# A change to a kernel

A Trainium2 kernel in raw Bass. Each change is traced through the code before it is run; then its result is given, and at the end why.

## The inputs

The reference program's inputs, by name, type and shape:

~~~text
L0_attn_x: float32 [1, 2048, 128]
L0_attn_w_down_q: float32 [64, 128]
L0_attn_w_down_kv: float32 [64, 128]
L0_attn_w_up_q: float32 [1024, 64]
L0_attn_w_up_k: float32 [1024, 64]
L0_attn_w_up_v: float32 [1024, 64]
L0_attn_w_out: float32 [128, 1024]
L0_attn_ln_scale: float32 [128]
L0_attn_ln_bias: float32 [128]
L0_ffn_Wg: float32 [16, 128]
L0_ffn_W1: float32 [16, 128, 128]
L0_ffn_b1: float32 [16, 128]
L0_ffn_W2: float32 [16, 128, 128]
L0_ffn_b2: float32 [16, 128]
L0_ffn_W3: float32 [16, 128, 128]
L0_ffn_b3: float32 [16, 128]
L1_attn_W_dkv: float32 [128, 32]
L1_attn_W_uk: float32 [32, 512]
L1_attn_W_uv: float32 [32, 512]
L1_attn_W_dq: float32 [128, 64]
L1_attn_W_uq: float32 [64, 512]
L1_attn_W_qr: float32 [64, 256]
L1_attn_W_kr: float32 [128, 32]
L1_attn_W_out: float32 [512, 128]
L1_attn_idx_wq: float32 [128, 256]
L1_attn_idx_wk: float32 [128, 64]
L1_attn_idx_w: float32 [4]
L1_attn_raw_delta: float32 [16]
L1_ffn_t_emb: float32 [4, 128]
L1_ffn_sw1: float32 [128, 256]
L1_ffn_sb1: float32 [256]
L1_ffn_sw3: float32 [128, 256]
L1_ffn_sb3: float32 [256]
L1_ffn_sw2: float32 [256, 128]
L1_ffn_sb2: float32 [128]
L1_ffn_w1: float32 [8, 128, 128]
L1_ffn_b1: float32 [8, 128]
L1_ffn_w2: float32 [8, 128, 128]
L1_ffn_b2: float32 [8, 128]
~~~

## The kernel

This version passes the check below. Parts that the changes do not touch are left out, as marked.

~~~python
import math
from contextlib import ExitStack
import numpy as np
import concourse.bass as bass
from concourse import mybir
F32 = mybir.dt.float32
F16 = mybir.dt.float16
BF16 = mybir.dt.bfloat16
U16 = mybir.dt.uint16
U32 = mybir.dt.uint32
ALU = mybir.AluOpType
ACT = mybir.ActivationFunctionType
AX = mybir.AxisListType
P = 128
T = 2048
NT = T // P
D = 128
CH = 512
# ... lines 19 to 30 left out
CKV = 32
# ... lines 32 to 34 left out
NIDX = 4
KTS = 96
LW = 64
FAR = KTS - LW
# ... lines 39 to 44 left out
        self.eng, self.sem, self.n = eng, sem, 0
    def mark(self, ins):
        ins.then_inc(self.sem, 1)
        self.n += 1
# ... lines 49 to 61 left out
def layer_norm(dve, own, src, dst, work, var_ready, std_ready, k, normed=None):
# ... lines 63 to 72 left out
        ins = dve.tensor_scalar(dst[:, i, :], src[:, i, :], mv[:, i, 0:1], rstd[:, i:i + 1], ALU.subtract, ALU.mult)
# ... lines 74 to 82 left out
def allocators(nc, ctx):
    return (lambda n, s, d: ctx.enter_context(nc.sbuf_tensor(n, s, d)),
            lambda n, s, d: ctx.enter_context(nc.psum_tensor(n, s, d)),
            lambda n: ctx.enter_context(nc.semaphore(n)))
# ... lines 87 to 91 left out
        sb, ps, sem = allocators(nc, ctx)
# ... lines 93 to 220 left out
KPAIR = KT0 // 2
STEPS = NCH * KPAIR
ALL = H0 * STEPS
QT = CH // P
# ... lines 225 to 257 left out
def heads(nc, dram, x, keep):
    with ExitStack() as ctx:
        sb, ps, sem = allocators(nc, ctx)
# ... lines 261 to 293 left out
        with nc.Block() as block:
# ... lines 295 to 377 left out
            def _(dve):
                def empty(kind, arg):
# ... lines 380 to 416 left out
                    elif kind == "out":
                        c = arg % NCH
                        dve.wait_ge(x_ready, 1)
                        rows = x[:, QT * c:QT * c + QT, :].rearrange("p t d -> p (t d)")
# ... lines 421 to 445 left out
            def _(pe):
                def fill(kind, arg):
# ... lines 448 to 451 left out
                    if kind == "rope":
                        of, h, c, part = arg
# ... lines 454 to 460 left out
                    elif kind == "v":
                        h, half = arg
# ... lines 463 to 509 left out
                def weigh(n, i):
                    g, h, kt = n // KPAIR, n // STEPS, 2 * (n % KPAIR) + i
# ... lines 512 to 518 left out
                    for t in range(QT):
                        queries = slice(t * P, (t + 1) * P)
                        out = acc[g % 2][:, t * (DH0 + 1):(t + 1) * (DH0 + 1)]
                        pe.matmul(out, probs_hi[:, n % SLOTS, i, queries], high, start=(kt == 0 and t == 0), stop=False,
                                  skip_group_check=True)
                        pe.matmul(out[:, 0:DH0], probs_hi[:, n % SLOTS, i, queries], low, start=False, stop=False,
                                  skip_group_check=True)
# ... lines 526 to 546 left out
def layer0_attention(nc, dram, x, ident):
    with ExitStack() as ctx:
        sb, _, sem = allocators(nc, ctx)
        keep = {"ident": ident, "ident16": sb("ident16", [P, P], F16)}
# ... lines 551 to 568 left out
def add_transposed(dve, pe, x, yT, ident, bank, turned, added):
# ... lines 570 to 577 left out
    def add():
        for c in range(NCH):
            dve.wait_ge(turned, c + 1)
            rows = x[:, 4 * c:4 * c + 4, :].rearrange("p t d -> p (t d)")
# ... lines 582 to 587 left out
DOWN_LAG = 3
def layer0_experts(nc, dram, x, ident, early, early_in):
    with ExitStack() as ctx:
        sb, ps, sem = allocators(nc, ctx)
# ... lines 592 to 616 left out
        work = norm_work(sb, "1")
# ... lines 618 to 640 left out
        with nc.Block() as block:
# ... lines 642 to 660 left out
            def _(act):
# ... lines 662 to 670 left out
                def split(e, m):
# ... lines 672 to 706 left out
            def _(pool):
# ... lines 708 to 712 left out
                def split(e, m):
# ... lines 714 to 729 left out
            def _(dve):
# ... lines 731 to 741 left out
                def mark(mask, n, count):
                    places = iota[:, 0:n].unsqueeze(1).broadcast_to([P, NT, n])
                    for k in range(count):
                        own.link(dve.tensor_tensor(hit[:, :, 0:n] if k else mask, places,
                                                   atf[:, :, k:k + 1].broadcast_to([P, NT, n]), ALU.is_equal))
                        if k:
                            own.link(dve.tensor_tensor(mask, mask, hit[:, :, 0:n], ALU.add))
                def add_bias(c):
                    dve.wait_ge(bias_full, c + 1)
                    dve.wait_ge(down_added, c + 1)
                    rows = x[:, 4 * c:4 * c + 4, :].rearrange("p t d -> p (t d)")
# ... lines 753 to 812 left out
            def _(pe):
# ... lines 814 to 859 left out
                def expert(e, m, ahead):
                    pe.wait_ge(w_lo_ready, e + 1)
                    for c in range(NCH):
# ... lines 863 to 876 left out
                        if not known(n, DOWN_LAG):
                            before = (c - DOWN_LAG) % NCH
# ... lines 879 to 883 left out
KW = CKV + ROPE1
# ... lines 885 to 887 left out
GROUP = 16
NG = P // GROUP
# ... lines 890 to 894 left out
RING = 4
# ... lines 896 to 900 left out
def index_width(t):
    return KTS if t == 0 else t * P + P - LW
def early_weights(early):
    used = 0
    def part(rows, *dims):
# ... lines 906 to 913 left out
def rotate(eng, own, dst, mu, cos, sin, turned, swapped):
    own.mark(eng.tensor_tensor(turned, mu, cos, ALU.mult))
    lo, hi = slice(0, HALF1), slice(HALF1, ROPE1)
    last = lambda ap, cols: ap[(slice(None),) * (ap.ndim - 1) + (cols,)]
# ... lines 918 to 921 left out
def projections1(nc, dram, x, ident, keep):
    with ExitStack() as ctx:
        sb, ps, sem = allocators(nc, ctx)
# ... lines 925 to 933 left out
        cos_k = sb("cos_k", [P, NT, ROPE1], F32)
        sin_k = sb("sin_k", [P, NT, ROPE1], F32)
        xn = u[:].rearrange("p t h r -> p t (h r)")[:, :, 0:D]
        near_key = keep["far"][RING - 1][:, 0:NT, :]
        last_e = e[:, NT - SOFT:].rearrange("p t h r -> p (t h r)")
        first_index = [last_e[:, P * t * (t + 1) // 2:P * t * (t + 1) // 2 + index_width(t)] for t in range(EARLY)]
        widest = index_width(EARLY - 1)
        first_relu = [keep["space"][:, 2 * T - (h + 1) * widest:2 * T - h * widest] for h in range(2)]
        first_relu.append(sb("first_relu", [P, widest], F32))
# ... lines 943 to 948 stand in the diff
        first_full, first_relued, first_scaled, first_summed, flip = (sem("first_" + n) for n in (
            "full", "relued", "scaled", "summed", "flip"))
        far, placeT, place_ready, far_in, angle, angles_in, queries_ready, rows_ready, table_out = (
            keep[n] for n in ("far", "placeT", "place_ready", "far_in", "angle", "angles_in", "queries_ready",
                              "rows_ready", "table_out"))
        (w_in, var, std, own_sem, normed, full, free, abs_ready, e_ready, u_ready, ln_ready,
         near_ready, hi_ready, low_free, mu_ready) = (sem("a1_" + n) for n in (
             "w_in", "var", "std", "own", "normed", "full", "free", "abs_ready", "e_ready",
# ... lines 957 to 963 stand in the diff
        queries = lambda lo, hi: [("q", t) for t in range(lo, hi)]
        jobs = [("wqq", 0), ("nout", 0), ("nout", 1), ("xnT", 0), ("ki", 0), ("qi", 0), ("xnT", 1), ("qi", NCH),
                ("kv", 0), ("qi", 2 * NCH), ("qi", 3 * NCH), ("xnT", 2), ("wall", 0), ("xnT", 3), ("kv", 1), ("ki", 1)]
        jobs += queries(0, 5) + [("ki", 2)] + queries(5, 9) + [("ki", 3)] + queries(9, NT)
        jobs += [("qi", i) for i in later] + [("near", c) for c in range(NCH)]
        by_vector = lambda kind, i: kind in ("ki", "qi")
        free_no = {j: n + 1 for n, j in enumerate(j for j in jobs if not by_vector(*j))}
        low_no = {j: n + 1 for n, j in enumerate(j for j in jobs if by_vector(*j))}
        scores = lambda t: [("score", t, h) for h in range(NIDX)]
        after = {
            ("kv", 0): [("begin", 0)],
            ("qi", 3 * NCH): [("finish", 0)],
            ("xnT", 2): scores(0) + [("rank", 0)],
            ("xnT", 3): scores(1),
            ("kv", 1): [("begin", 1)],
# ... lines 979 to 993 left out
        with nc.Block() as block:
            @block.sync
            def _(sp):
                for dst, src in loads:
                    sp.dma_start(dst[:], dram[src]).then_inc(w_in, 16)
                for k in range(2):
                    for j, n in enumerate(ANGLES):
                        sp.dma_start(angle[k][:, j], dram[n][:, SPIN * k:SPIN * k + SPIN, :]).then_inc(angles_in[k], 16)
                for k in range(2):
                    sp.wait_ge(rows_ready, k + 1)
                    sp.dma_start(keep["table"][k * FIRST_ROWS:(k + 1) * FIRST_ROWS, :].rearrange(
                        "(t p) d -> p t d", p=P), rows[:, of_keys(k), :]).then_inc(table_out[k], 16)
                for k in range(2):
                    sp.wait_ge(table_out[k], 16)
            @block.gpsimd
            def _(pool):
                pool.wait_ge(table_out[0], 16)
                for t, i in gather_list()[:FIRST_GATHERS]:
                    if i == 0:
                        pool.wait_ge(place_ready, t + 1)
                    pool.indirect_dma_start(far[t][:, i, :], None, keep["table"][0:FIRST_ROWS, :],
                                            bass.IndirectOffsetOnAxis(ap=placeT[t][:, i:i + 1], axis=0)
                                            ).then_inc(far_in[t][i // 16], 16)
            @block.scalar
            def _(act):
# ... lines 1019 to 1033 left out
                def drain(n):
                    kind, i = jobs[n]
                    src = bank[n % 4]
# ... lines 1037 to 1055 left out
                for n, job in enumerate(jobs):
                    drain(n)
                    for kind, *which in after.get(job, []):
                        if kind == "begin":
                            k, = which
                            act.wait_ge(free, free_no[("q", SOFT * (k - 1) - 1) if k >= 2 else ("kv", k)])
                            if k == 1 + NT // SOFT:
                                act.wait_ge(place_ready, EARLY)
# ... lines 1064 to 1073 left out
            def _(dve):
# ... lines 1075 to 1077 left out
                def new_keys(k):
                    dve.wait_ge(mu_ready, k + 1)
                    dve.tensor_copy(rows[:, of_keys(k), CKV:], mu_k[:, of_keys(k)]).then_inc(rows_ready, 1)
# ... lines 1081 to 1098 left out
                def first_sum(t, h):
# ... lines 1100 to 1103 left out
                    else:
                        dve.wait_ge(first_summed, (NIDX - 1) * t + h - 1)
                    dve.scalar_tensor_tensor(first_index[t], first_relu[h - 1][:, 0:w], keep["idx_w"][:, h:h + 1],
                                             first_index[t], ALU.mult, ALU.add).then_inc(first_summed, 1)
                def first_rank(t):
# ... lines 1109 to 1115 stand in the diff
                        own.link(dve.max_index(first_place[:, r:r + 8], first_top[:], values))
                        if r + 8 < FAR:
                            own.link(dve.match_replace(values, first_top[:], values, -3.4e38))
                    if t:
                        dve.transpose(placeT[t][:], first_place[:]).then_inc(place_ready, 1)
# ... lines 1121 to 1123 left out
                    for b in range(4):
                        part = slice(P // 2 + 32 * (b // 2), P // 2 + 32 * (b // 2) + 32)
# ... lines 1126 to 1129 left out
                        else:
                            own.wait()
                            ins.then_inc(place_ready, 1)
                for n, (kind, i) in enumerate(jobs):
                    src = bank[n % 4]
# ... lines 1135 to 1139 left out
                    elif kind == "qi":
                        low = qi[DH1:, i // NCH, (i % NCH) * CH:(i % NCH + 1) * CH]
                        dve.wait_ge(hi_ready, low_no[kind, i])
                        dve.tensor_tensor(low, src[DH1:, :], low, ALU.subtract).then_inc(low_free, 1)
# ... lines 1144 to 1169 left out
            def _(pe):
                def fill(n):
                    kind, i = jobs[n]
                    b = bank[n % 4]
                    before = jobs[n - 4] if n >= 4 else None
                    if before in free_no:
                        pe.wait_ge(free, free_no[before])
                    if before in low_no:
                        pe.wait_ge(low_free, low_no[before])
# ... lines 1179 to 1184 left out
                    elif kind == "kv":
                        pe.wait_ge(free, free_no["xnT", 2 * i + 1])
# ... lines 1187 to 1193 left out
                    elif kind == "wall":
                        pe.wait_ge(free, free_no["wqq", 0])
                        ins = mm(b[:], wdqT, wqq.rearrange("p h c -> p (h c)"))
                    elif kind == "q":
                        pe.wait_ge(free, free_no["wall", 0])
                        ins = mm(b[:], xnT[:, i * P:(i + 1) * P], wq_all)
                    elif kind == "ki":
                        pe.wait_ge(free, free_no["xnT", i])
# ... lines 1202 to 1213 left out
                def first_score(t, h):
                    n, w = NIDX * t + h + 1, index_width(t)
                    queries = slice(t * P, (t + 1) * P)
                    if n == 1:
                        pe.wait_ge(low_free, low_no["qi", NCH * (NIDX - 1)])
# ... lines 1219 to 1221 left out
                    pe.matmul(first_bank[n % 2][:, 0:w], qi[0:DH1, h, queries], ki_lo[:, 0:w], start=False, stop=True
                              ).then_inc(first_full, 1)
                for n, job in enumerate(jobs):
                    fill(n)
                    for kind, *which in after.get(job, []):
# ... lines 1227 to 1233 stand in the diff
RANK_SLOTS = NG * (NT - 2) - 3
RANK_OPS = 1 + TOP_OPS
RANK_FIXED = 64
Q_SLOTS = (0, 3, 4, 7)
def index_schedule():
    slots = {}
    steps = []
    for n in range(EARLY, NT + 1):
        idx = [("idx", n, i) for i in range(len(index_chunks(n)) * NIDX)] if n < NT else []
# ... lines 1243 to 1257 left out
def selected_schedule(slot, ranking):
    j = slot - A_SLOT
    group = lambda kind, j: [(kind, j // NG, j % NG)] if 0 <= j < NT * NG else []
    before = [w[1:] for w in ranking.get(slot - 1, []) if w[0] == "idx"]
    t, c, y = j // NG, (j + 1) // NG - 1, (j + 1) // NG - 2
    sums = {2: [("p", c, 0)], 3: [("p", c, 2), ("p", c, 4)], 4: [("ctx", c, 0)], 6: [("p", c, 1), ("p", c, 3)],
            7: [("p", c, 5), ("ctx", c, 1)]}
    work = [("relu", *w) for w in before]
    work += group("score", j - 1)
# ... lines 1267 to 1272 stand in the diff
    work += sums.get((j + 1) % NG, []) if 0 <= c < NT else []
    work += [("sum", *w) for w in before]
    work += ranking.get(slot, [])
    k = (j + 3 + NG) // (NG * SPIN)
# ... lines 1277 to 1282 stand in the diff
SHARED_WEIGHTS = ("sw1", "sw3", "sw2", "sb13", "sb2", "e1_b1", "e1_b2")
def by_class(ap, c):
    return ap[:, c * CH:(c + 1) * CH].rearrange("p (r j) -> p r j", r=E1)
def shared_weights(space):
    used = 2 * T
    def part(*dims):
        nonlocal used
        ap = space[:, used:used + math.prod(dims)]
        used += math.prod(dims)
        return ap if len(dims) == 1 else ap.rearrange("p (a b) -> p a b", a=dims[0])
    return part(HS), part(HS), part(KS, D), part(2, KS), part(1), part(E1), part(TOPK1, E1)
# ... lines 1294 to 1302 stand in the diff
    return [(lo, min(lo + CH, index_width(t))) for lo in range(0, index_width(t), CH)]
def selected_attention(nc, dram, x, ident, keep):
    with ExitStack() as ctx:
        sb, ps, sem = allocators(nc, ctx)
        rows, QN, near, nout, ctxT, qi, ki_hi, ki_lo, mask = (
            keep[n] for n in ("rows", "queries", "near_keys", "nout", "ctxT", "qi", "ki_hi", "ki_lo", "mask"))
        space, ahead = keep["space"], keep["ahead"]
        index = [space[:, i * T:(i + 1) * T] for i in range(2)]
        relu = [space[:, 2 * T + i * CH:2 * T + (i + 1) * CH] for i in range(NIDX - 1)]
        top = sb("a1_top", [P, 8], F32)
        place = sb("place", [P, FAR], U32)
        placeT, far, place_ready, far_in = (keep[n] for n in ("placeT", "far", "place_ready", "far_in"))
        turned = sb("far_turned", [P, 16, ROPE1], F32)
        swapped = sb("far_swapped", [P, 16, ROPE1], F32)
        angle, angles_in, queries_ready = keep["angle"], keep["angles_in"], keep["queries_ready"]
        qT = [sb(f"qT{i}", [2 * KW, 2, 32, 4, H1], F32) for i in range(2)]
# ... lines 1319 to 1324 stand in the diff
        turn = [ps(f"a1_turn{i}", [P, CH], F32) for i in range(2)]
        idx = [ps(f"a1_idx{i}", [P, CH], F32) for i in range(2)]
        ctxp = ps("a1_ctx", [P, CH], F32)[BESIDE, :]
        (idx_full, relu_ready, summed, own_sem, keys_ready, turn_full, turn_free, score_full, first_ready,
         shift_ready, exp_ready, den_ready, normed, ctx_full, ctx_copied) = (sem("a1_" + n) for n in (
# ... lines 1330 to 1344 stand in the diff
                def angles(k):
                    sp.wait_ge(queries_ready, 2 * (k - 1))
# ... lines 1347 to 1358 stand in the diff
                for ap, name in zip(shared_weights(space), SHARED_WEIGHTS):
                    sp.dma_start(ap, dram[name]).then_inc(ahead["shared_in"], 16)
                sp.wait_ge(ahead["shared_in"], len(SHARED_WEIGHTS) * 16)
            @block.gpsimd
            def _(pool):
                for t, i in gather_list()[FIRST_GATHERS:]:
                    m = t % RING
                    if i == 0:
                        pool.wait_ge(place_ready, t + 1)
                        if t >= RING:
                            pool.wait_ge(ctx_full, 2 * (t - RING + 1))
                    pool.indirect_dma_start(far[m][:, i, :], None, keep["table"],
                                            bass.IndirectOffsetOnAxis(ap=placeT[t % PLACES][:, i:i + 1], axis=0)
                                            ).then_inc(far_in[m][i // 16], 16)
            @block.scalar
            def _(act):
                def empty_turn(kind, t, i):
                    n = turn_no[kind, t, i]
                    src = turn[n % 2]
                    act.wait_ge(turn_full, n)
                    if kind == "q":
                        if t >= 2:
                            act.wait_ge(score_full, (t - 1) * NG)
                        half = slice(4 * (i % 2), 4 * (i % 2) + 4)
                        ins = act.activation(qT[t % 2][0:KW, 1 - i // 2, :, :, half].rearrange("k i a h -> k h a i"),
                                             src[0:KW, :].rearrange("k (h a i) -> k h a i", h=4, a=4), ACT.Copy)
                    elif kind == "far":
# ... lines 1386 to 1391 stand in the diff
                        ins = act.activation(probsT[:, i // 2, HALF * (i % 2):HALF * (i % 2) + HALF, :],
                                             src[:].rearrange("p (g l) -> p g l", g=HALF), ACT.Copy)
                    ins.then_inc(turn_free, 1)
                def normed_ahead(part):
                    if part == 0:
                        act.wait_ge(ahead["var"], 1)
                        act.activation(ahead["norm"][3][:], ahead["norm"][2][:], ACT.Sqrt).then_inc(ahead["std"], 1)
                    elif part >= 3:
                        c = part - 3
                        act.wait_ge(ahead["full"], c + 1)
                        if c == 0:
# ... lines 1403 to 1408 stand in the diff
                    elif kind == "ahead":
                        normed_ahead(t)
                    elif kind == "relu":
                        n = idx_no["idx", t, i]
                        lo, hi = index_chunks(t)[i // NIDX]
                        act.wait_ge(idx_full, n)
                        h, values = i % NIDX, index[t % 2][:, lo:hi]
                        if h and n > NIDX:
                            act.wait_ge(summed, sums_done(n - NIDX))
                        elif h == 0 and t >= 2 and i == 0:
                            act.wait_ge(place_ready, t - 1)
# ... lines 1420 to 1425 left out
                    elif kind == "exp":
                        n = t * NG + i
                        act.wait_ge(shift_ready, n + 1)
                        if t >= 1 and i % HALF == 0:
                            act.wait_ge(turn_full, turn_no["p", t - 1, 4 + i // HALF])
                        act.activation(probs[:, i, :], score[n % 3][:, 0:SC], ACT.Exp, bias=biggest[:, i:i + 1],
                                       accum_out=den[:, i:i + 1]).then_inc(exp_ready, 1)
                    elif kind == "norm":
                        row = probs[:, i, :]
                        act.wait_ge(den_ready, t * NG + i + 1)
                        act.activation(row, row, ACT.Copy, scale=den[:, i:i + 1]).then_inc(normed, 1)
                    elif kind == "ctx":
                        act.wait_ge(ctx_full, 2 * t + i + 1)
                        if t >= 1:
                            act.wait_ge(turn_full, turn_no["y", t - 1, 0])
                        half = ctxT.rearrange("c h (a i) -> c i a h", a=4)[:, 16 * i:16 * i + 16]
# ... lines 1442 to 1446 left out
            def _(dve):
                own = Order(dve, own_sem)
                def rank(t, i):
                    w = index_width(t)
                    values = index[t % 2][:, 0:w]
# ... lines 1452 to 1459 stand in the diff
                    elif i % 3 == 2:
                        own.wait()
                        own.mark(dve.max_index(place[:, r:r + 8], top[:], values))
                    elif r + 8 < FAR:
                        own.wait()
# ... lines 1465 to 1475 stand in the diff
                        kind, t, i = rotations[n - 1]
                        if kind == "keys":
                            dve.wait_ge(keys_ready, keys_no(t, i))
                        else:
                            dve.wait_ge(queries_ready, 2 * t + 2)
                def normed_ahead(part):
# ... lines 1482 to 1495 left out
                    elif part == 1:
                        inverse_root(dve, own, work, ahead["var"], ahead["std"], 0)
                    elif part >= 2 and part < 2 + AHEAD:
                        dve.wait_ge(place_ready, NT)
                        for n in range(4 * (part - 2), 4 * (part - 2) + 4):
# ... lines 1501 to 1509 stand in the diff
                        n = idx_no["idx", t, i]
                        h = i % NIDX
                        lo, hi = index_chunks(t)[i // NIDX]
                        values = index[t % 2][:, lo:hi]
# ... lines 1514 to 1516 left out
                        if h == 1:
                            dve.wait_ge(first_ready, (n - 1) // NIDX + 1)
                        else:
                            dve.wait_ge(summed, sums_done(n - 1))
                        dve.scalar_tensor_tensor(values, relu[h - 1][:, 0:hi - lo], keep["idx_w"][:, h:h + 1], values,
# ... lines 1522 to 1528 stand in the diff
                        rotate(dve, own, part, part, every(keep["cos_far"]), every(keep["sin_far"]), turned[:],
                               swapped[:]).then_inc(keys_ready, 1)
                    elif kind == "spin":
                        tiles = slice(SPIN * t, SPIN * t + SPIN)
# ... lines 1533 to 1543 left out
                    elif kind == "max":
                        n = t * NG + i
                        dve.wait_ge(score_full, n + 1)
                        if t >= 1:
                            dve.wait_ge(exp_ready, n - NG + 1)
                        dve.tensor_reduce(biggest[:, i:i + 1], score[n % 3][:, 0:SC], AX.X, ALU.max, negate=True
                                          ).then_inc(shift_ready, 1)
                    elif kind == "y":
                        n = turn_no[kind, t, i]
                        dve.wait_ge(turn_full, n)
                        dve.tensor_tensor(x[:, t, :], x[:, t, :], turn[n % 2][:, 0:P], ALU.add).then_inc(y_added, 1)
                    elif kind == "den":
                        dve.wait_ge(exp_ready, t * NG + i + 1)
# ... lines 1557 to 1562 stand in the diff
                    before = order[n - 3] if n > 2 else None
                    if before and before[0] == "y":
# ... lines 1565 to 1570 stand in the diff
                        pe.wait_ge(keys_ready, keys_no(t, i // 2))
                    if kind == "p":
                        pe.wait_ge(normed, t * NG + HALF * (i % 2 + 1))
                    if kind == "y":
# ... lines 1575 to 1591 left out
                    ins.then_inc(turn_full, 1)
                def scores(t, g):
                    n = t * NG + g
                    b = score[n % 3]
                    pe.wait_ge(turn_free, max(free_no["q", t, 3], free_no["far", t, g // 2]))
# ... lines 1597 to 1606 left out
                    for j in range(4):
                        i = 4 * g + j
                        half = slice(KW * (i % 2), KW * (i % 2) + KW)
# ... lines 1610 to 1613 left out
                def sums(t, c):
                    pe.wait_ge(turn_free, free_no["p", t, 4 + c])
# ... lines 1616 to 1623 left out
                    for i in range(16 * c, 16 * c + 16):
                        cols = slice((i % 4) * 32, (i % 4 + 1) * 32)
                        ins = pe.matmul(ctxp[:, (i % 16) * 32:(i % 16 + 1) * 32], far[t % RING][:, i % gathers(t), 0:CKV],
                                        probsT[:, 2, i // 4, cols], start=False, stop=(i % 16 == 15),
                                        skip_group_check=True)
                    ins.then_inc(ctx_full, 1)
                def turn_ahead(c):
# ... lines 1631 to 1633 left out
                    else:
                        pe.wait_ge(relu_ready, len(idx_no))
# ... lines 1636 to 1639 left out
                for kind, t, i in schedule:
# ... lines 1641 to 1648 left out
                    elif kind == "idx":
# ... lines 1650 to 1657 left out
                        pe.matmul(out, qi[0:DH1, h, queries], ki_lo[:, lo:hi], start=False, stop=True
                                  ).then_inc(idx_full, 1)
def layer1_attention(nc, dram, x, ident, space, early_in, ahead):
    with ExitStack() as ctx:
        sb, _, sem = allocators(nc, ctx)
        near_keys = sb("near_keys", [P, P + T], F32)
        beside = lambda n: near_keys[BESIDE, n * H1 * D:(n + 1) * H1 * D].rearrange("c (h d) -> c h d", h=H1)
        keep = {
# ... lines 1666 to 1668 left out
            "rows": sb("rows", [P, NT, KW], F32),
            "queries": sb("queries", [P, NT, H1, QW], F32),
            "near_keys": near_keys[0:KW, :],
            "nout": beside(0),
            "ctxT": beside(1),
            "qi": sb("qi", [P, NIDX, T], F16),
# ... lines 1675 to 1681 stand in the diff
            "cos_far": sb("cos_far", [P, ROPE1], F32),
            "sin_far": sb("sin_far", [P, ROPE1], F32),
            "far": [sb(f"far{i}", [P, 32, KW], F32) for i in range(RING)],
            "placeT": [sb(f"placeT{i}", [P, FAR], U32) for i in range(PLACES)],
            "far_in": [[sem(f"far_in{i}{half}") for half in range(2)] for i in range(RING)],
            "place_ready": sem("a1_place_ready"),
            "rows_ready": sem("rows_ready"),
            "table_out": [sem(f"table_out{i}") for i in range(2)],
            "angle": [sb(f"angle{i}", [P, 4, SPIN, ROPE1], F32) for i in range(2)],
            "angles_in": [sem(f"angles_in{i}") for i in range(2)],
            "queries_ready": sem("queries_ready"),
# ... lines 1693 to 1699 left out
CLASS = T // E1
KS = HS // P
# ... lines 1702 to 1705 left out
def layer1_experts(nc, dram, x, ident, space, ahead):
    with ExitStack() as ctx:
        sb, ps, sem = allocators(nc, ctx)
# ... lines 1709 to 1716 left out
        part = [sb(f"e1_part{i}", [P, CLASS], F32) for i in range(2)]
        work = ahead["norm"]
# ... lines 1719 to 1722 left out
        (w_in, var, std, own_sem, normed, xnT_full, xnT_ready, up_full, act_ready, hid_ready, hid_used,
         down_read, y_ready, y_turned, out_ready, out_done) = (
             sem("e1_" + n) for n in (
# ... lines 1726 to 1728 left out
        loads = [(w1, "e1_w1"), (w2, "e1_w2")]
        SHARED = NCH * KS
        ROUTED = E1 * TOPK1
        with nc.Block() as block:
            @block.sync
            def _(sp):
                for dst, src in loads:
                    sp.dma_start(dst[:], dram[src]).then_inc(w_in, 16)
                rows = dram["out"].rearrange("(t p) d -> p t d", p=P)
# ... lines 1738 to 1803 left out
            def _(pe):
# ... lines 1805 to 1809 left out
                def rise(n):
                    if n >= 2:
                        pe.wait_ge(act_ready, n - 1)
                    if n < SHARED:
# ... lines 1814 to 1816 left out
                        cols, half = slice(c * CH, (c + 1) * CH), slice(k * P, (k + 1) * P)
# ... lines 1818 to 1824 left out
                def fall(n):
                    if n < SHARED:
                        out, k, last = n // KS, n % KS, KS - 1
                        pe.wait_ge(hid_ready, n + 1)
                        w, width = sw2[:, k, :], CH
                    else:
                        r, k = (n - SHARED) // TOPK1, (n - SHARED) % TOPK1
                        out, last = NCH + r, TOPK1 - 1
# ... lines 1833 to 1839 left out
                for n in range(SHARED + ROUTED):
# ... lines 1841 to 1844 left out
                    if n == SHARED:
                        pe.wait_ge(w_in, len(loads) * 16)
# ... lines 1847 to 1852 left out
def build(nc, dram):
    with ExitStack() as ctx:
        sb, _, sem = allocators(nc, ctx)
# ... lines 1856 to 1858 left out
        space, early_in = sb("space", [P, 2 * T + 3 * CH], F32), sem("early_in")
        layer0_experts(nc, dram, x, ident, space, early_in)
        ahead = {n: sem("ahead_" + n) for n in ("shared_in", "var", "std", "normed", "full", "copied")}
# ... lines 1862 to 1864 left out
def tables():
# ... lines 1866 to 1875 left out
    place = np.arange(T)
# ... lines 1877 to 1881 left out
        for part, table in zip(("cos_", "sin_"), turn(steps, scale)):
# ... lines 1883 to 1891 left out
    s = np.arange(WIN)[None, None, :] - P
    gathered = np.broadcast_to(np.arange(P)[None, None, :] // FAR == quarter[:, None, None], (P, NG, P))
    first_gathered = (l >= LW) & (np.arange(P)[None, None, :] // FAR == (l - LW) // 16)
    first = np.where(l < LW, (s >= 0) & (s < KTS), (s > l - LW) & (s <= l))
    rest = (s > l - LW) & (s <= l)
# ... lines 1897 to 1902 stand in the diff
    even_odd = np.concatenate([np.arange(0, DH0, 2), np.arange(1, DH0, 2)])
    odd_even = np.concatenate([np.arange(1, DH0, 2), np.arange(0, DH0, 2)])
    twice = lambda w, axis: np.concatenate([w, w], axis)
# ... lines 1906 to 1908 left out
    m = {
# ... lines 1910 to 1934 left out
        "idx_w": np.tile(a["L1_attn_idx_w"], (P, 1)),
# ... lines 1936 to 1947 left out
def kernel(**inputs):
# ... lines 1949 to 1951 left out
    arrays, dram = {}, {}
    host = layouts({k: np.asarray(v) for k, v in inputs.items()})
    host.update(tables())
    for name, a in host.items():
        a = np.ascontiguousarray(a)
# ... lines 1957 to 1962 stand in the diff
    return r.results[0]["out_0"].reshape(1, T, D)
~~~

## The check

Each version is built for the chip and then run in the instruction-level simulator with its race detector on. The run must end, and the outputs must be finite and agree with the reference within bounds. A version can fail by a data race, a semaphore race, a deadlock, NaN or inf, wrong values, a read of memory that it has not written, or a refusal by the build. The simulator fills memory that was never written with NaN and refuses most reads of bytes that still belong to an earlier tile.

## Change 1, to the kernel above

~~~diff
--- before.py
+++ after.py
@@ -943,6 +943,7 @@
         first_top = sb("first_top", [P, 8], F32)
         first_place = sb("first_place", [P, FAR], U32)
         flipped = sb("first_flipped", [P, FAR], U32)
+        cap0 = sb("cap0", [P, KTS], F32)
         work = norm_work(sb, "2")
         bank = [ps(f"a1_bank{i}", [P, CH], F32) for i in range(4)]
         first_bank = [ps(f"first_bank{i}", [P, CH], F32) for i in range(2)]
@@ -957,7 +958,7 @@
              "u_ready", "ln_ready", "near_ready", "hi_ready", "low_free", "mu_ready"))
         rows, QN, near, nout, qi, ki_hi, ki_lo = (
             keep[n] for n in ("rows", "queries", "near_keys", "nout", "qi", "ki_hi", "ki_lo"))
-        loads = [(keep["idx_w"], "idx_w"), (keep["cap0"], "cap0"), (keep["cap"], "cap"), (cos_k, "cos_k"), (sin_k, "sin_k"),
+        loads = [(keep["idx_w"], "idx_w"), (cap0, "cap0"), (keep["cap"], "cap"), (cos_k, "cos_k"), (sin_k, "sin_k"),
                  (keep["mask"], "mask_first"), (keep["unit"], "unit"), (keep["cos_far"], "cos_far"),
                  (keep["sin_far"], "sin_far")]
         later = [i for i in range(NIDX * NCH) if i % NCH]
@@ -1109,7 +1110,7 @@
                     values = first_index[t]
                     dve.wait_ge(w_in, len(loads) * 16)
                     dve.wait_ge(first_summed, (NIDX - 1) * (t + 1))
-                    last, cap = (values, keep["cap0"]) if t == 0 else (values[:, index_width(t) - P:], keep["cap"])
+                    last, cap = (values, cap0) if t == 0 else (values[:, index_width(t) - P:], keep["cap"])
                     own.link(dve.tensor_tensor(last, last, cap[:], ALU.min))
                     for r in range(0, FAR, 8):
                         own.link(dve.max(first_top[:], values))
@@ -1227,7 +1228,12 @@
                         if kind == "score":
                             first_score(*which)
 NPAIR = NG // 2
-PLACES = 6
+PLACES = 5
+MADE = (3, 5, 7)
+MADE_AT = 1 - NG
+PER = 4
+MAKES = FAR // PER
+SPLIT = MADE[-1] + 1
 A_SLOT = 2
 AHEAD = NCH - 1
 AHEAD_SLOT = NG * (NT - 2) + A_SLOT
@@ -1267,6 +1273,8 @@
     work += [("q", 0, i) for i in range(4)] if j == 0 else []
     work += [("y", y, 0)] if (j + 1) % NG == 0 and 0 <= y < NT else []
     work += [("far", t, j % NG // 2)] if j % 2 == 0 and 0 <= t < NT else []
+    made = j - 1 - MADE_AT
+    work += [("make", made // NG, made % NG)] if made // NG in MADE else []
     work += group("max", j - 2) + group("exp", j - 3)
     work += [("q", t + 1, Q_SLOTS.index(j % NG))] if j % NG in Q_SLOTS and 0 <= t < NT - 1 else []
     work += group("den", j - 4) + group("norm", j - 5)
@@ -1277,6 +1285,8 @@
     work += [("spin", k, 0)] if (j + 3 + NG) % (NG * SPIN) == 0 and 0 < k < NT // SPIN else []
     part = slot - AHEAD_SLOT
     work += [("ahead", part, 0)] if 0 <= part < 3 + AHEAD else []
+    t = (j - MADE_AT) // NG
+    work += [("hot", t, (j - MADE_AT) % NG)] if t in MADE else []
     ahead = j + 2
     work += [("keys", ahead // NG, ahead % NG // HALF)] if ahead % HALF == 0 and 0 <= ahead < NT * NG and ahead != HALF else []
     return work
@@ -1294,9 +1304,9 @@
 def gathers(t):
     return 32 if t else 16
 def gather_list():
-    return [(t, i) for t in range(NT) for i in range(gathers(t))]
+    return [(t, i) for t in range(NT) if t not in MADE for i in range(gathers(t))]
 def landed(t, half):
-    return 256 * (t // RING + (0 if t % RING == 0 and half else 1))
+    return 256 * sum(s not in MADE and s + half > 0 for s in range(t % RING, t + 1, RING))
 def keys_no(t, half):
     return 2 * t + half if t else 1
 def index_chunks(t):
@@ -1319,6 +1329,9 @@
         farT = sb("farT", [2 * KW, 2, 4, P], F32)
         probs = sb("a1_probs", [P, NG, SC], F32)
         probsT = sb("a1_probsT", [P, 3, NG, P], F32)
+        split = sb("keys_split", [P, SPLIT, 2 * KW], F16)
+        key_id = sb("key_id", [P, SPLIT], F32)
+        placeB = QN[:, 0:3].rearrange("p t h c -> p (t h c)").bitcast(F16)[:, 0:FAR * P]
         biggest = sb("biggest", [P, NG], F32)
         den = sb("a1_den", [P, NG], F32)
         score = [ps(f"a1_score{i}", [P, CH], F32) for i in range(3)]
@@ -1330,15 +1343,32 @@
              "idx_full", "relu_ready", "summed", "own2", "keys_ready", "turn_full", "turn_free",
              "score_full", "first_ready", "shift_ready", "exp_ready", "den_ready", "normed_p", "ctx_full", "ctx_copied"))
         mask_in, y_added, q_copied = (sem(n) for n in ("mask_in", "y_added", "q_copied"))
+        key_id_in, high_ready, split_ready, place_out, placeB_in, hot_ready, hot_used = (sem("a1_" + n) for n in (
+            "key_id_in", "high_ready", "split_ready", "place_out", "placeB_in", "hot_ready", "hot_used"))
         sums_done = lambda n: n - (n + NIDX - 1) // NIDX
         ranking = index_schedule()
         schedule = [w for slot in range(A_SLOT + (NT + 1) * NG) for w in selected_schedule(slot, ranking)]
-        TURNS = ("q", "far", "p", "y")
+        TURNS = ("q", "far", "make", "p", "y")
         order = [w for w in schedule if w[0] in TURNS]
         turn_no = {w: n + 1 for n, w in enumerate(order)}
         free_no = {w: n + 1 for n, w in enumerate(w for w in order if w[0] != "y")}
         idx_no = {w: n + 1 for n, w in enumerate(w for w in schedule if w[0] == "idx")}
         rotations = [w for w in schedule if w[0] in ("keys", "spin")]
+        hots = [(t, k, kt) for t in MADE for k in range(MAKES) for kt in range(t + 1)]
+        hot_no = {h: n + 1 for n, h in enumerate(hots)}
+        inner_no = {h: n + 1 for n, h in enumerate(h for h in hots if h[2] < h[0])}
+        def places16(t):
+            return placeT[t % PLACES][:].bitcast(F16)[:, 0:FAR]
+        def ring_of(t):
+            return NIDX * (2 if t > MADE[0] else 1)
+        def hot_tile(t, k, kt):
+            e = (k * (t + 1) + kt) % ring_of(t)
+            return qi[:, e % NIDX, (e // NIDX) * CH:(e // NIDX + 1) * CH]
+        def wait_used(eng, t, k, kt):
+            if kt < t:
+                eng.wait_ge(hot_used, inner_no[t, k, kt])
+            else:
+                eng.wait_ge(turn_full, turn_no["make", t, k])
         with nc.Block() as block:
             @block.sync
             def _(sp):
@@ -1347,12 +1377,27 @@
                     for j, n in enumerate(ANGLES):
                         sp.dma_start(angle[k % 2][:, j], dram[n][:, SPIN * k:SPIN * k + SPIN, :]
                                      ).then_inc(angles_in[k % 2], 16)
+                def spread_places(t):
+                    n = MADE.index(t)
+                    sp.wait_ge(place_ready, t + 1)
+                    for b in range(P // 32):
+                        sp.dma_start(dram["places"][n].rearrange("(i b r) -> b i r", i=32, b=P // 32)[b],
+                                     places16(t)[32 * b:32 * b + 32, :]).then_inc(place_out, 16)
+                    sp.wait_ge(place_out, (n + 1) * (P // 32) * 16)
+                    if n == 0:
+                        sp.wait_ge(turn_free, free_no["q", 2, 3])
+                    else:
+                        sp.wait_ge(hot_ready, hot_no[MADE[n - 1], MAKES - 1, MADE[n - 1]])
+                    sp.dma_start(placeB, dram["places"][n:n + 1].broadcast_to([P, FAR * P])).then_inc(placeB_in, 16)
+                sp.dma_start(key_id[:], dram["key_id"]).then_inc(key_id_in, 16)
                 for t in range(NT):
                     if t == 2:
                         sp.wait_ge(score_full, NG)
                         sp.dma_start(mask[:], dram["mask"]).then_inc(mask_in, 16)
                     sp.wait_ge(turn_free, free_no["q", t, 1])
                     sp.dma_start(qT[t % 2][KW:2 * KW, 1], qT[t % 2][0:KW, 1]).then_inc(q_copied, 16)
+                    if t + 1 in MADE:
+                        spread_places(t + 1)
                     if t % SPIN and 2 + t // SPIN < NT // SPIN:
                         angles(2 + t // SPIN)
                 sp.wait_ge(summed, sums_done(len(idx_no)))
@@ -1386,6 +1431,12 @@
                         if NPAIR * t + i >= 2:
                             act.wait_ge(score_full, 2 * (NPAIR * t + i - 1))
                         ins = act.activation(farT[:, i % 2, :, :], src[:].rearrange("k (i l) -> k i l", i=4), ACT.Copy)
+                    elif kind == "make":
+                        if i == 0:
+                            if t >= RING:
+                                act.wait_ge(ctx_full, 2 * (t - RING + 1))
+                        ins = act.activation(far[t % RING][:, PER * i:PER * i + PER, :],
+                                             src[:, 0:PER * KW].rearrange("p (i k) -> p i k", i=PER), ACT.Copy)
                     elif kind == "p":
                         if t >= 1:
                             act.wait_ge(ctx_full, 2 * (t - 1) + i % 2 + 1)
@@ -1403,6 +1454,7 @@
                             act.wait_ge(place_ready, NT)
                         act.activation(by_class(index[1], c), idx[c % 2][:].rearrange("p (j r) -> p r j", r=E1), ACT.Copy
                                        ).then_inc(ahead["copied"], 1)
+                act.activation(split[:, :, 0:KW], rows[:, 0:SPLIT, :], ACT.Copy).then_inc(high_ready, 1)
                 for kind, t, i in schedule:
                     if kind in TURNS and kind != "y":
                         empty_turn(kind, t, i)
@@ -1452,8 +1504,8 @@
                     r = 8 * ((i - 1) // 3)
                     if i == 0:
                         dve.wait_ge(summed, sums_done(idx_no["idx", t, len(index_chunks(t)) * NIDX - 1]))
-                        cols, cap = (slice(0, w), keep["cap0"]) if t == 0 else (slice(w - P, w), keep["cap"])
-                        own.mark(dve.tensor_tensor(values[:, cols], values[:, cols], cap[:], ALU.min))
+                        last = values[:, w - P:w]
+                        own.mark(dve.tensor_tensor(last, last, keep["cap"][:], ALU.min))
                     elif i % 3 == 1:
                         own.wait()
                         own.mark(dve.max(top[:], values))
@@ -1465,11 +1517,16 @@
                         own.mark(dve.match_replace(values, top[:], values, -3.4e38))
                     else:
                         own.wait()
-                        if t >= PLACES:
-                            before = t - PLACES
+                        before = t - PLACES
+                        if before in MADE:
+                            dve.wait_ge(place_out, (MADE.index(before) + 1) * (P // 32) * 16)
+                        elif before >= 0:
                             for half in range(2):
                                 dve.wait_ge(far_in[before % RING][half], landed(before, half))
-                        dve.transpose(placeT[t % PLACES][:], place[:]).then_inc(place_ready, 1)
+                        if t in MADE:
+                            dve.tensor_copy(places16(t), place[:]).then_inc(place_ready, 1)
+                        else:
+                            dve.transpose(placeT[t % PLACES][:], place[:]).then_inc(place_ready, 1)
                 def rotated_before(unit):
                     n = rotations.index(unit)
                     if n:
@@ -1501,9 +1558,27 @@
                             ins = dve.tensor_scalar(index[0][:, n * D:(n + 1) * D], x[:, n, :], mv[:, n, 0:1],
                                                     rstd[:, n:n + 1], ALU.subtract, ALU.mult)
                         ins.then_inc(ahead["normed"], 1)
+                def hot(t, k):
+                    if k == 0:
+                        dve.wait_ge(placeB_in, 16 * (MADE.index(t) + 1))
+                        dve.wait_ge(idx_full, idx_no["idx", ring_of(t) - 1, len(index_chunks(ring_of(t) - 1)) * NIDX - 1])
+                    for kt in range(t + 1):
+                        o = hots.index((t, k, kt)) - hots.index((t, 0, 0))
+                        if o >= ring_of(t):
+                            wait_used(dve, *hots[hots.index((t, k, kt)) - ring_of(t)])
+                        elif k == 0 and kt == 0 and t > MADE[0]:
+                            wait_used(dve, *hots[hots.index((t, 0, 0)) - 1])
+                        dve.tensor_scalar(hot_tile(t, k, kt), placeB[:, k * CH:(k + 1) * CH], key_id[:, kt:kt + 1], None,
+                                          ALU.is_equal).then_inc(hot_ready, 1)
+                dve.wait_ge(high_ready, 1)
+                dve.wait_ge(key_id_in, 16)
+                dve.tensor_tensor(split[:, :, KW:], rows[:, 0:SPLIT, :], split[:, :, 0:KW], ALU.subtract
+                                  ).then_inc(split_ready, 1)
                 for kind, t, i in schedule:
                     if kind == "ahead":
                         normed_ahead(t)
+                    elif kind == "hot":
+                        hot(t, i)
                     elif kind == "rank":
                         rank(t, i)
                     elif kind == "sum":
@@ -1522,7 +1597,10 @@
                                                  ALU.mult, ALU.add).then_inc(summed, 1)
                     elif kind == "keys":
                         m = t % RING
-                        dve.wait_ge(far_in[m][i], landed(t, i))
+                        if t in MADE:
+                            dve.wait_ge(turn_free, free_no["make", t, MAKES // 2 * (i + 1) - 1])
+                        else:
+                            dve.wait_ge(far_in[m][i], landed(t, i))
                         every = lambda ap: ap[:].unsqueeze(1).broadcast_to([P, 16, ROPE1])
                         part = far[m][:, 16 * i:16 * i + 16, CKV:]
                         rotated_before((kind, t, i))
@@ -1557,6 +1635,19 @@
                         dve.reciprocal(den[:, i:i + 1], den[:, i:i + 1]).then_inc(den_ready, 1)
             @block.tensor
             def _(pe):
+                def make_keys(b, t, k):
+                    if k == 0:
+                        pe.wait_ge(split_ready, 1)
+                    for kt in range(t + 1):
+                        pe.wait_ge(hot_ready, hot_no[t, k, kt])
+                        for part in range(2):
+                            for i in range(PER):
+                                ins = pe.matmul(b[:, i * KW:(i + 1) * KW], hot_tile(t, k, kt)[:, i * P:(i + 1) * P],
+                                                split[:, kt, part * KW:(part + 1) * KW], start=(kt + part + i == 0),
+                                                stop=(kt == t and part == 1), skip_group_check=True)
+                        if kt < t:
+                            ins.then_inc(hot_used, 1)
+                    return ins
                 def fill_turn(kind, t, i):
                     n = turn_no[kind, t, i]
                     b = turn[n % 2]
@@ -1565,6 +1656,9 @@
                         pe.wait_ge(y_added, before[1] + 1)
                     elif before:
                         pe.wait_ge(turn_free, free_no[before])
+                    if kind == "make":
+                        make_keys(b, t, i).then_inc(turn_full, 1)
+                        return
                     if kind == "q" and i == 0:
                         pe.wait_ge(queries_ready, 2 * (t // SPIN) + 2)
                     if kind == "far" and i % 2 == 0:
@@ -1675,7 +1769,6 @@
             "ki_hi": sb("ki_hi", [P, T], F16),
             "ki_lo": sb("ki_lo", [DH1, T], F16),
             "idx_w": sb("idx_w", [P, NIDX], F32),
-            "cap0": sb("cap0", [P, KTS], F32),
             "cap": sb("cap", [P, P], F32),
             "mask": sb("mask", [P, NG, SC], U16),
             "unit": sb("unit", [P, P], U16),
@@ -1897,6 +1990,7 @@
     for name, keep in (("mask_first", [first, first_gathered]), ("mask", [rest, gathered])):
         t[name] = bfloat16(np.where(np.concatenate(keep, 2), 0.0, -1e30))
     t["unit"] = bfloat16(np.eye(P))
+    t["key_id"] = (P * np.arange(SPLIT)[None, :] + np.arange(P)[:, None]).astype(f32)
     t["iota"] = np.tile(np.arange(E0, dtype=f32), (P, 1))
     return t
 def layouts(a):
@@ -1957,6 +2051,7 @@
         arrays["in_" + name] = a
         dram[name] = nc.dram_tensor("in_" + name, a.shape, mybir.dt.from_np(a.dtype), kind="ExternalInput").ap()
     dram["out"] = nc.dram_tensor("out_0", (T, D), F32, kind="ExternalOutput").ap()
+    dram["places"] = nc.dram_tensor("places", (len(MADE), FAR * P), F16, kind="Internal").ap()
     dram["key_table"] = nc.dram_tensor("key_table", (T, KW), F32, kind="Internal").ap()
     build(nc, dram)
     r = run(nc, [arrays], core_ids=[0])
~~~

### Trace

1. The diff in order.
 - `cap0` moves from `keep` to a local `sb` in `projections1`; its load and its `first_rank` use follow.
 - `PLACES` goes 6 to 5; `MADE = (3, 5, 7)`, `MADE_AT = 1 - NG`, `PER = 4`, `MAKES = 8`, `SPLIT = 8` are added.
 - The schedule gains `make` and `hot`.
 - `gather_list` and `landed` skip MADE tiles.
 - New SBUF: `split`, `key_id`; `placeB` aliases `QN`; hot tiles alias `qi`.
 - Seven semaphores are added, and `make` joins TURNS.
 - sync gains `spread_places`; scalar drains `make` and writes the high halves; vector gains the f16 place copy, `hot` and the split; tensor gains `make_keys`.
 - Host: `key_id`, and DRAM `places`.

2. Constants. P=128, NG = 128//16 = 8, since GROUP is 16. So MADE_AT = -7. FAR = 32, KTS = 96, KW = CKV+ROPE1 = 32+ROPE1. CH = 512 = PER*P, so one hot tile holds four gather columns for 128 partitions. FAR*P = 4096 f16 = 8192 bytes; `placeB` takes QN[:, 0:3], so 3*H1*QW*4 bytes must be at least 8192. qT has shape [2*KW, 2, 32, 4, H1], and `half` slices of four up to 8 give H1 = 8; QW must be at least 86. The q turn is KW = 32+ROPE1 rows from a source that the left-out lines size. `x` `d` is 128 wide; QW is not printed. Line 1575 on transposes QN. `placeB` would be refused if QW were small; the deciding definition is left out.

3. Does `rank` at t reach a full-width cap without `cap0`? `index_schedule` runs n from EARLY, so t=0 is handled only in `first_rank`, where width 96 uses local `cap0`. For t>=EARLY≥1, `values[:, w-P:w]` equals the old slice. The load remains in `loads`, and its count is unchanged at nine. Closed by `for n in range(EARLY, NT + 1)`.

4. Which tiles are ranked early? EARLY is not printed as a number. `first_rank(t)` still transposes the U32 `first_place` into `placeT[t]`, for 0<t<EARLY. If EARLY > 3, tile 3 would be transposed while `spread_places(3)` reads f16 from it. `first_index` sits inside last_e; `act.wait_ge(place_ready, EARLY)` and `scores(0)`, `scores(1)` appear, with the `after` entries up to `("kv", 1)` shown. `index` reuse waits `t >= 2 and i == 0: place_ready, t-1`, consistent with a small EARLY. `hot` waits on `idx_no["idx", ring_of(t)-1, ...]`: for t=3 that needs key ("idx", 3, ...), since ring_of = NIDX = 4; so EARLY ≤ 3. A KeyError is avoided only then, which suits a value of 2 or 3.

5. Hot tiles on `qi`. ring_of(3)=4: e in 0..3 gives `qi[:, e, 0:512]`, query tiles 0..3. The wait on idx of tile 3's last job ensures the PE has read those queries. ring_of(5)=8: e 4..7 gives columns 512:1024, tiles 4..7; wait idx 7's last. Are those idx matmuls done early enough? idx runs ahead by about two tiles: RANK_SLOTS = NG*(NT-2)-3 spreads the ranking, so tile n's ranking is complete before attention t=n-2 or so.
 Hot for t starts at j = MADE_AT + NG*t = 8t-7, slot 8t-5 with A_SLOT 2. For t=5 that is slot 35, and needs idx of tile 7 (index_width(7) = 960, so two chunks, eight jobs). The PE performs idx in its own schedule order. If idx 7 lies at a later slot than PE waits that depend on hot 5, there is a cycle. `make` for t=5 starts at j=8*5-6=34, slot 36.

6. Where does idx 7 fall? The rankings cover EARLY..15 in RANK_SLOTS = 109 slots. If slots are proportional to work (`RANK_OPS = 1 + TOP_OPS`, `RANK_FIXED = 64`, index width), the early tiles are narrower and take fewer slots. TOP_OPS for FAR 32 is about 11 or 12. Cost per tile is about RANK_FIXED*ops + width*ops: widths 192 to 1984 for t=1..15 (64 + 128t). With EARLY=3 the sum over 3..15 of 128+128t is 128*(13+117)=16640; through tile 6 it is 128*(4+18)=2816, a fraction 0.17, slot 18 or so; through tile 7, 0.23, slot 25. With EARLY=2 the fractions are 3200/17024=0.19 and 0.25, slots 20 and 27. The idx of n+1 goes with ranking n in this arrangement. Both are before slot 35. Tile 3 idx is before slot 19 likewise; ranking 3 ends near slot 3. For t=7, slot 51, the same tile 7 suffices. Order holds if the left-out schedule weights by width.

7. Does `spread_places(t)` arrive in time? It is issued by sync at loop trip t-1, after `turn_free` of ("q", t-1, 1). q of tile 2 is scheduled at j in {8+0,3,4,7}: i=1 at j=11, slot 13. Sync then waits `place_ready` 4, writes DRAM, then for n=0 waits `free_no["q", 2, 3]`, j=15, slot 17. Hot(3,0) is at j=17. The hot needs placeB; scalar drains q 2,3 at slot 17, before vector's slot 19 hot. No cycle. For t=5: sync trip 4, q(4,1) at j=27, slot 29; waits hot 3's last, slot 26. Hot 5 at 35. Closed.

8. `placeB` over QN tiles 0..2: all q for tile 2 are drained after `free_no["q",2,3]`, which follows PE reads. Does the spin touch QN tiles 0..2? `spin` t covers SPIN tiles from SPIN*t, and the q of a tile waits on `queries_ready` for its spin, so the spins of tiles 0..2 are done before q of tile 2 is drained. Rewriting by n=1 follows the last hot(3) by `hot_ready`. The later broadcast is ordered.

9. DRAM layout. place16 rows: partition p=32b+i? `tensor_copy(places16, place)` leaves queries on partitions and r on columns; destination `(i b r)` writes index i*128+b*32+r. For partition 32b+i, this is column i*128 + (b*32+r). The old `dve.transpose` works on 32x32 blocks: placeT[32b+r, i] = place[32b+i, r]. So gather i on partition 32b+r has key place[32b+i, r], matching exactly. placeB[:, k*512 + i*128 + p] holds that for PER gathers. Good. The u32 to f16 value is at most 2048, but the max for t=7 is 960-ish, exact.

10. Index to key: key_id[p, kt] = 128kt+p; the matmul contracts over p, output partition is column p, key row split. `kt` runs to t, index_width(7)=960 <1024. SPLIT=8. `rows` is [P, NT, KW] with table written "(t p) d", matching. `index_width(3)=448`. Fine. f16 high plus f16 low gives about 22 bits.

11. PSUM start: `start=(kt+part+i==0)` clears the bank's bits once; later columns overwrite then accumulate, as the Trainium skill's PSUM page states for disjoint columns. 4*KW ≤ 512. `hot_tile` is f16 stationary with 128 columns. Legal.

12. Hot ring. t=3, k: e=(4k+kt)%4; 4 tiles per k. Hot(3,1,0) waits `wait_used(3,0,0)`, inner 1. o=7 waits kt=3: `turn_full` of make(3,0), at slot 20. Vector at hot(3,1), slot 20; PE make(3,0) at slot 20 as well, made index j-1-MADE_AT: slot 20 has j=18, made=24, t=3, 0. PE must reach it: previous items in PE slot 20 are scores j-1 and far, which need vector work of slots ≤19. In vector's slot-20 order, max, den and sums precede hot. PE ordering before make: score(j-1), `q`, `y`, `far`. far at slot 20 needs keys from slot earlier. Turn banks: make waits for the turn two before, drained by scalar. Closed. For t=5, 6 tiles per k, ring 8: o=8 waits tile 0 of make k=0. The first of t=5 waits make(3,7), overwritten ones complete. For t=7, 8 per ring, e restarts at 0 with only the last hot of 5 waited for; PE in-order completion closes it.

13. `far[t % RING]`: tile 3 goes to far[3], which aliases `near_key` earlier in `projections1`; that block ends first. Tile 7 waits `ctx_full` 2*(7-4+1)=8. Tile 5 waits 4. Pool for t=4 waits `place_ready` 5, not affected by far order. `landed(7, .)` skips; tile 11 landed: s in 3,7,11, only 11: 256. `landed(5)` unused. FIRST_GATHERS precedes tile 3 and pool uses far[t] there. `sums` at t=3 uses far through `keys_ready`, or non-rope columns: keys waits `turn_free` of make 8th half. `keys(3,0)` at ahead=24, j=22, slot 24; needs make(3,3), slot 23. Half 1 at j=26, slot 28, needs make(3,7), slot 27. Good. PE far reads wait keys_ready.

14. `placeT` reuse. PLACES 5: tile 8 uses slot 3 and waits `place_out` 64. Tile 10 waits 128, tile 12 waits 192. Does rank 8 run on vector before `spread_places(3)` finishes? Rank 8 ends near slot 34; tile 3's spread is by slot 13. Rank 10: fraction about 0.47, slot 51; spread 5 is at slot 29. Rank 12 about 0.66, slot 72; spread 7 at trip 6, slot 45. Tiles 6,7,9 wait for far_in of 1,2,4: rank 6 ends near slot 20; gather of tile 1 needs only place. Rank 7 needs tile 2: gather 2 into far[2], no ctx. Rank 9 near slot 42 needs tile 4 gather, ctx_full 2, about slot 16. Rank 11 needs tile 6: ctx_full 6, slot 30. Wait values: tile 6 `landed` 512; far_in[2] gets tile 2 and 6. Fine. Placing the wait on half counts for shared semaphores is unchanged.

15. `place_out`: four DMAs per spread, wait on the total 64(n+1), with none ahead of the earlier total. `qi` hot writes cover 128 partitions including `qi[DH1:]`; PE reads the queries there, 0:DH1 or all, up to idx 7's last job. `split` reads of `rows` precede nothing that writes them. Tensor `low` inputs are legal mixed dtypes. `rows` data is complete from the earlier block. `make` activation and QN bitcast are ordinary views.

16. Space: split 8*2*KW*2 bytes = 32*KW, about 1.5 to 2 KiB, key_id 32; placeT and cap0 return 512 bytes. The total cannot be formed from the printed lines. The riskiest access is `hot` overwriting `qi` columns 512:1024 for tile 5, closed by `dve.wait_ge(idx_full, idx_no[...])`, provided PE reaches idx 7 before its slot 36. No fault was established; a pass is forecast, with a cycle or lack of space as residual risk.

Verdict before the run: it passes the check (chance of passing: 72 in 100).

### Result

The version deadlocked.

~~~text
DeadlockException: Deadlock detected!
simulate(): machine quiescent with 13 timeline(s) still parked — deadlock:
  Core 0: ACT waits for DVE, DVE waits for PL, PL waits for PE, PE waits for ACT.
  The program has branches, so an instruction said to be still to come may never run.
  Core 0: ACT is stuck at I-35861 (Activation, kernel.py:1472): a1_place_ready (Sem184) is 5 and must be >= 6. DVE I-37841 (TensorCopy, kernel.py:1527) would add 1, but DVE is stuck at it; 10 more instructions would add to it.
  Core 0: DVE is stuck at I-37841 (TensorCopy, kernel.py:1527): far_in01 (Sem177) is 0 and must be >= 256. PL I-34754 (DMACopy, kernel.py:1415) would add 16, but comes 33 instructions after I-34705, where PL is stuck; 47 more instructions would add to it.
  Core 0: PL is stuck at I-34705 (RegisterMove, just before kernel.py:1415): a1_ctx_full (S
~~~

## Trying a fix

DVE is parked at the `tensor_copy` for a tile in MADE, which would raise `a1_place_ready` from 5 to 6: rank 5. There `before` is 5 - 5 = 0, and `far_in01` is `far_in[0][1]`. Tile 0 has 16 gathers, all in half 0, so its half-1 count must be 0. The rewritten `landed` tests `s + half > 0`: it gives 0 for half 0 and 256 for half 1, the reverse of the old formula. Only tile 4 can first raise `far_in01`; PL is parked on `a1_ctx_full`, where the message is cut, likely for tile 0's sums. ACT's wait for 6 closes the cycle. The same slip lets `keys` (0, 0) wait for nothing and swaps tile 4's 512 and 256. A repair must count tile 0 in half 0 only; `landed` serves every such wait.

~~~diff
--- before.py
+++ after.py
@@ -1307,5 +1307,5 @@
     return [(t, i) for t in range(NT) if t not in MADE for i in range(gathers(t))]
 def landed(t, half):
-    return 256 * sum(s not in MADE and s + half > 0 for s in range(t % RING, t + 1, RING))
+    return 256 * sum(s not in MADE and s >= half for s in range(t % RING, t + 1, RING))
 def keys_no(t, half):
     return 2 * t + half if t else 1
~~~

`landed(0, 0)` becomes 256 and `landed(0, 1)` 0, so rank 5 needs only tile 0's gathers, which wait for no `ctx_full`. Tile 4 gets 512 and 256, tile 8 gets 768 and 512; rings 1 to 3 keep their counts. No space changes. The printed waits of `hot`, `make` and `keys` point backwards in the schedule if idx 7 precedes slot 35. The code past this deadlock has not run, so a hidden race or wrong value remains possible. Chance of passing: 82 in 100.

The patched version passed the check.

The run confirms the cure: with `s >= half` in `landed`, the version ended and passed in the simulator, and the patched version was not run on a chip. The patch restores the counts of the gathered tiles and gives up no part of the change. Both printed callers, `rank` and `keys`, take the corrected value. The pass does not show what tile 4's swapped counts would have done, since no run reached them with the fault.

## Why change 1 failed

The deciding rule is the code's own: a wait may ask for no more than increments that do not themselves depend on it can supply, and it must ask for all that its data needs and nothing else orders. `.then_inc(far_in[t][i // 16], 16)` with `return 32 if t else 16` fixes that supply for each half. The old formula protected the passing kernel with `0 if t % RING == 0 and half`. A chip would hang too, since the only later increments of that semaphore come from gathers that stand behind the same cycle.

The trace in hindsight. Step 14 went wrong, after a gap in step 13. The two steps worked out `landed` values only for tiles 11 and 6, whose sums never include s=0, the one case that the test `s + half > 0` treats specially. Step 14 listed the reuse waits as "Tiles 6,7,9 wait for far_in of 1,2,4" and left out tile 5, the one tile for which `before` is 0. It then closed with "Placing the wait on half counts for shared semaphores is unchanged", which was assumed: the body of `landed` had been rewritten. Putting t=0 into the old and new formulas, half 0 first, gives 256, 0 against 0, 256, and `gathers(0)` is 16, so the swap shows on the printed lines. The step's "ctx_full 6, slot 30" also gives `j` in place of the slot: the last "ctx" entry of tile 2 stands at j = 30, which is slot 32, and nothing turns on it.

Step 16's forecast of a pass therefore failed. Its residual risk of a cycle came about, but not through `hot` overwriting `qi`: the message names DVE's wait in rank 5, and the same `hot` code stands in the patched version, which passed.

To carry over. When a function giving a semaphore's expected count is rewritten, evaluate old and new at its exceptional arguments, here tile 0 and each half, against the increments issued, and trace each wait that uses it, since a count can be too low as well as too high.
